# A change to a kernel

A Trainium2 kernel in raw Bass. Each change is traced through the code before it is run; then its result is given, and at the end why.

## The inputs

From the reference program:

~~~python
kernel_name = 'mk_flamingo_gated_d2_seqx_r8_9a86ac'
~~~

The reference program's inputs, by name, type and shape:

~~~text
x: float32 [4, 256, 256]
ctx_512: float32 [4, 256, 64]
g_xattn: float32 [2]
g_ffn: float32 [2]
L0_xattn_W0: float32 [8, 64, 32]
L0_xattn_a_self0: float32 [8, 32]
L0_xattn_a_neigh0: float32 [8, 32]
L0_xattn_b0: float32 [8, 32]
L0_xattn_W1: float32 [8, 256, 32]
L0_xattn_a_self1: float32 [8, 32]
L0_xattn_a_neigh1: float32 [8, 32]
L0_xattn_b1: float32 [8, 32]
L0_ffn_gate_w: float32 [704, 256]
L0_ffn_up_w: float32 [704, 256]
L0_ffn_down_w: float32 [256, 704]
L0_ffn_gate_s: float32 [704]
L0_ffn_up_s: float32 [704]
L0_ffn_down_s: float32 [256]
L1_xattn_Wq: float32 [64, 64]
L1_xattn_Wk: float32 [64, 64]
L1_xattn_gamma_raw: float32 []
L1_ffn_gate_w: float32 [8, 256]
L1_ffn_w1: float32 [8, 512, 256]
L1_ffn_w2: float32 [8, 256, 512]
L1_ffn_w3: float32 [8, 512, 256]
~~~

## The kernel

This version passes the check below. Parts that the changes do not touch are left out, as marked.

~~~python
from contextlib import ExitStack
import concourse.bass as bass
from concourse import mybir
F32, I32, U32, BF16 = mybir.dt.float32, mybir.dt.int32, mybir.dt.uint32, mybir.dt.bfloat16
ALU = mybir.AluOpType
ACT = mybir.ActivationFunctionType
AX = mybir.AxisListType
P = 128
B, N, C = 4, 256, 256
T = B * N // P
D = 64
H, FO = 8, 32
# ... lines 13 to 15 left out
FULL = INTER // P
TAIL = INTER - FULL * P
E, F = 8, 512
TOPK = max(1, int(N * 0.3))
ROUNDS = -(-TOPK // 8)
GUESS, AIM, SLOPES = 0.524, TOPK - 9, (100.0, 140.0)
HUGE = 2.0 ** 100
# ... lines 23 to 32 stand in the diff
EPS = 1e-5
BIG = 1e10
# ... lines 35 to 42 left out
def build(nc, x_in, ctx2_in, g_xattn, g_ffn, gamma, w0_in, w0T_in, b0_in, w1_in, w1T_in, a_in, b1_in,
          gw_in, uw_in, dw_in, gs_in, us_in, ds_in, wq_in, wk_in, rg_in, e1_in, e3_in, e2_in,
          out, force_general=False):
    xn3_dram = nc.dram_tensor("xn3_rows", [B * N, C], F32, kind="Internal").ap()
    f_dram = [nc.dram_tensor(f"graph_rows{b}", [N, C], F32, kind="Internal").ap() for b in range(B)]
    ctx = ExitStack()
    with ctx:
        def sb(name, shape, dt=F32):
            return ctx.enter_context(nc.sbuf_tensor(name, shape, dt))
        def sem(name):
            return ctx.enter_context(nc.semaphore(name))
        PS = ctx.enter_context(nc.psum_tensor("PS", [P, 8, 512], F32))
        ident = sb("ident", [P, P])
        ident16 = sb("ident16", [P, P], BF16)
        ones = sb("ones", [P, P])
        before = sb("before", [P, P])
        ones16 = sb("ones16", [P, P], BF16)
        before16 = sb("before16", [P, P], BF16)
# ... lines 61 to 70 stand in the diff
        node16 = sb("node16", [P, 2], BF16)
        x = sb("x", [P, T, C])
# ... lines 73 to 85 left out
        e1 = sb("e1", [P, E * 1024])
        e3 = sb("e3", [P, E * 1024])
        e2 = sb("e2", [P, E * 1024])
# ... lines 89 to 123 left out
        work = sb("work", [P, 2, N])
# ... lines 125 to 180 left out
        spare = sb("spare", [P, E])
        left = sb("left", [P, E])
# ... lines 183 to 197 stand in the diff
        sli = sb("sli", [P, 2 * T], I32)
        sji = sb("sji", [P, 2 * T], I32)
        spi = sb("spi", [P, 2 * T], I32)
# ... lines 201 to 203 left out
        RB = sb("RB", [P, 6, 2 * T, NL], BF16)
        PA = h0T[:, 0, 0:4 * P].bitcast(BF16).rearrange("p (t n) -> p t n", t=2 * HT)
        PB = h0T[:, 1, :].bitcast(BF16).rearrange("p (t n) -> p t n", t=2 * T)
        ids = [sb("ids_early", [P, E], U32), sb("ids_late", [P, NL], U32)]
        rest_ids = [sb("rest_early", [P, E]), sb("rest_late", [P, NL])]
# ... lines 209 to 214 stand in the diff
        hhT = [hT[:, 2 + q, :] for q in range(2)]
        xgT = [hT[:, 5, q * C:(q + 1) * C].rearrange("p (k n) -> p k n", k=2) for q in range(2)]
# ... lines 217 to 233 left out
        consts = sem("consts")
# ... lines 235 to 239 left out
        pool_passed = sem("pool_passed")
# ... lines 241 to 308 left out
        eoff_ready = sem("eoff_ready")
        blocks_ready = sem("blocks_ready")
        list_done = sem("list_done")
# ... lines 312 to 317 stand in the diff
        up1_done = sem("up1_done")
        up3_done = sem("up3_done")
        silu_ready = sem("silu_ready")
        gated = sem("gated")
        hhT_done = sem("hhT_done")
        hhT_copied = sem("hhT_copied")
        y_done = sem("y_done")
        y_scaled = sem("y_scaled")
        sidx_set = sem("sidx_set")
        scattered = sem("scattered")
# ... lines 328 to 335 left out
        TURN_BANK = (6, 7, 5, 7)
        KEPT_BANK = 6
        COUNT_BANK = (0, 5)
        LIST_AT = ((2, 0), (6, C), (7, 0), (5, 0))
        Y_BANK = 6
# ... lines 341 to 370 left out
        DVE_ORDER = [("split_bias", 0), ("hidden_elu", 0), ("hidden_elu", 1), ("top", 0), ("hot", 0), ("feat_elu", 0, 0), ("feat_elu", 0, 1),
# ... lines 372 to 383 left out
                     ("ids", 0), ("odds", 0), ("ffn_down", 2),
                     ("attn_stats", 2), ("ffn_down", 3), ("attn_stats", 3), ("attn_scale", 2), ("keep", 1),
                     ("attn_scale", 3), ("gate", 0), ("attn", 1), ("attn_out", 2), ("moe_stats", 2),
# ... lines 387 to 393 stand in the diff
                      ("gather", 0), ("gather", 1), ("gather", 2), ("gather", 3), ("attn_stats", 2), ("attn_stats", 3),
# ... lines 395 to 401 stand in the diff
        HEAD_STEPS = 12
        PRE_STEPS, MID_STEPS, POST_STEPS = 8, 7, 6
# ... lines 404 to 418 stand in the diff
            xv = x_in.rearrange("(t p) c -> p t c", p=P)
            sp.dma_start(ctx2[:, 0:N], ctx2_in[:, 0:N]).then_inc(ctx_loaded[0], 16)
            sp.dma_start(w0x[:, 0:H * FO], w0_in).then_inc(w0_loaded, 16)
            sp.dma_start(w1x[:, :, 0:H * FO], w1_in.rearrange("(k p) n -> p k n", p=P)).then_inc(w1_loaded, 16)
            sp.dma_start(x[:, 0:HT, :], xv[:, 0:HT, :]).then_inc(x_loaded[0], 16)
            sp.dma_start(ctx2[:, N:2 * N], ctx2_in[:, N:2 * N]).then_inc(ctx_loaded[1], 16)
            sp.dma_start(gates[:, 0:2], rows(g_xattn)).then_inc(gates_loaded, 16)
            sp.dma_start(gates[:, 2:4], rows(g_ffn)).then_inc(gates_loaded, 16)
            sp.dma_start(gates[:, 4:5], rows(gamma)).then_inc(gates_loaded, 16)
            sp.dma_start(x[:, HT:T, :], xv[:, HT:T, :]).then_inc(x_loaded[1], 16)
            def load_up(w, src):
                sp.dma_start(w[:, :, :], src.rearrange("(k p) n -> p k n", p=P)).then_inc(ffn_loaded, 16)
# ... lines 431 to 433 left out
            def load_weights(e, pieces):
                for w, src in pieces:
                    sp.dma_start(w[:, e * 1024:(e + 1) * 1024], src[e]).then_inc(experts_loaded[e], 16)
# ... lines 437 to 460 left out
            for p, (t, n) in enumerate(PARTS):
                if p == 2:
                    sp.wait_ge(ffn_u_done, 2 * FULL)
                    sp.wait_ge(ffn_g_done, 2 * IT)
                    for e in (5, 6):
                        load_weights(e, ((e1, e1_in), (e3, e3_in)))
                    sp.wait_ge(down_done, len(PARTS))
                    for e in (5, 6):
                        load_weights(e, ((e2, e2_in),))
                sp.wait_ge(x3_ready, p + 1)
                sp.dma_start(out.rearrange("(t p) c -> p t c", p=P)[:, t:t + n, :],
                             xr[:, t:t + n, :]).then_inc(out_stored[p], 16)
                sp.wait_ge(xn_ready, XT["turn_moe", p] + 1)
                sp.dma_start(xn3_dram.rearrange("(t p) c -> p t c", p=P)[:, t:t + n, :],
                             xn[:, t % HT:t % HT + n, :]).then_inc(rows_stored[p], 16)
# ... lines 476 to 481 stand in the diff
            def own(ins):
                done[0] += 1
                ins.then_inc(pool_done, 1)
                pool.wait_ge(pool_done, done[0])
            pool.memset(ones[:, :], 1.0).then_inc(ones_ready, 1)
            pool.memset(b1_rows[:, 0, :], 0.0).then_inc(b1_row_zero, 1)
            pool.iota(later_part[:, 1:2], [[0, 1]], base=0, channel_multiplier=1, allow_small_or_imprecise_dtypes=True).then_inc(b1_row_zero, 1)
            pool.memset(nhalf[:, :], -0.5).then_inc(consts, 1)
            pool.memset(one8[:, :], 1.0).then_inc(consts, 1)
            own(pool.memset(ident[:, :], 0.0))
            pool.affine_select(out=ident[:, :], in_=ident[:, :], compare_op=ALU.not_equal, fill=1.0,
                               base=0, pattern=[[-1, P]], channel_multiplier=1).then_inc(consts, 1)
            own(pool.memset(before[:, :], 1.0))
            pool.affine_select(out=before[:, :], in_=before[:, :], compare_op=ALU.is_gt, fill=0.0,
                               base=0, pattern=[[1, P]], channel_multiplier=-1).then_inc(consts, 1)
            pool.memset(ones16_bias[:, :], 1.0).then_inc(consts, 1)
# ... lines 498 to 509 stand in the diff
                pool.iota(token[:, 0, h * 2 * HT:(h + 1) * 2 * HT], [[0, 2], [P, HT]], base=h * HT * P - PAD,
                          channel_multiplier=0, **small).then_inc(consts, 1)
            pool.iota(token[:, 1, :], [[0, 2 * T]], base=0, channel_multiplier=1, **small).then_inc(consts, 1)
            pool.memset(dw[0:P - TAIL, FULL, :], 0.0).then_inc(consts, 1)
            pool.memset(hT[0:P - TAIL, FULL, :], 0.0).then_inc(consts, 1)
            pool.wait_ge(consts, 4)
            pool.tensor_copy(ident16[:, :], ident[:, :]).then_inc(consts, 1)
            pool.tensor_copy(before16[:, :], before[:, :]).then_inc(consts, 1)
            pool.memset(half_power[:, :], 0.5).then_inc(consts, 1)
            pool.memset(norms[:, :, :], 0.0).then_inc(consts, 1)
            own(pool.iota(node[:, :], [[P, 2]], base=0, channel_multiplier=1, **small))
            pool.tensor_copy(node16[:, :], node[:, :]).then_inc(consts, 1)
            pool.wait_ge(consts, CONSTS)
            bound = pool.to_reg(B * N - 1)
# ... lines 524 to 531 left out
            def spread(h):
                cols = slice(h * HT, (h + 1) * HT)
# ... lines 534 to 540 left out
            def gather_rows(b):
                pool.wait_ge(index_ready, b // 2 + 1)
                pool.wait_ge(feat_stored[b], 16)
                for t in range(2 * b, 2 * b + 2):
                    pool.sem_inc(pool_passed)
                    pool.indirect_dma_start(
                        out=picked[:, t, :], out_offset=None, in_=f_dram[b],
                        in_offset=bass.IndirectOffsetOnAxis(ap=gix[:, t:t + 1], axis=0),
                        bounds_check=last_node, oob_is_err=False).then_inc(row_picked[t], 16)
# ... lines 550 to 552 left out
            def gather(j):
                h, at = place(j)
                if j % E == 0:
                    pool.wait_ge(list_ready, h + 1)
                    wait_rows(h)
                if j in (0, HT):
                    pool.wait_ge(a2_ready, HT + j)
                if j >= E:
                    pool.wait_ge(xgT_done, j - E + 1)
                pool.sem_inc(pool_passed)
                pool.indirect_dma_start(
                    out=xg[j % E], out_offset=None, in_=xn3_dram[0:(HN, B * N)[h], :],
                    in_offset=bass.IndirectOffsetOnAxis(ap=ids[h][:, at:at + 1], axis=0),
                    bounds_check=(half_bound, bound)[h], oob_is_err=False).then_inc(gathered[j % E], 16)
            def scatter(j):
                h, at = place(j)
                if j == 0:
                    pool.wait_ge(out_stored[0], 16)
                    pool.wait_ge(out_stored[1], 16)
# ... lines 572 to 602 stand in the diff
                    deviations(name, *at)
                elif name == "hidden_low":
# ... lines 605 to 607 left out
                elif name == "gather_rows":
                    gather_rows(*at)
                elif name == "gather":
# ... lines 611 to 634 stand in the diff
            act.dma_start(b0[:, :], b0_in).then_inc(b0_loaded, 16)
            act.wait_ge(b1_row_zero, 2)
            act.dma_start(b1_rows[0:3, 0, :], b1_in.rearrange("h f -> (h f)").rearrange("(a n) -> a n", a=1).to_broadcast([3, C])).then_inc(b1_row_loaded, 16)
# ... lines 638 to 644 left out
            def mix_in(h):
                act.wait_ge(qk_done, 1)
                act.activation(mix, PS[:, 2, 0:D], copy).then_inc(qk_copied, 1)
# ... lines 648 to 652 left out
            def sims(h):
                for q in range(2 * h, 2 * h + 2):
                    act.wait_ge(sim_done, q + 1)
                    act.activation(sim[:, 2 * q:2 * q + 2, :],
                                   PS[:, SIM_BANK[q], :].rearrange("p (a n) -> p a n", a=2),
                                   copy, scale=1.0 / 16.0).then_inc(sim_copied, 1)
# ... lines 659 to 781 left out
            def copy_x_over(j, q):
                act.wait_ge(xgT_done, j + 1)
                act.activation(xgT[q], PS[:, 4, q * 256:(q + 1) * 256].rearrange("p (k n) -> p k n", k=2),
                               copy).then_inc(xgT_copied, 1)
            def copy_x(j):
                if j >= 2:
                    act.wait_ge(up3_done, j - 1)
                copy_x_over(j, j % 2)
            def silu_over(j, q):
                act.wait_ge(up1_done, j + 1)
                act.activation(th[:, q, :], PS[:, q, :], ACT.Silu).then_inc(silu_ready, 1)
            def silu(j):
                if j >= 2:
                    act.wait_ge(gated, j - 1)
                silu_over(j, j % 2)
            def copy_hhT(o, q):
                act.wait_ge(hhT_done, o + 1)
                act.activation(hhT[q], PS[:, 5, :], copy).then_inc(hhT_copied, 1)
            def scale_y(j):
                h, at = place(j)
# ... lines 802 to 815 stand in the diff
                         gates=gates_in, graph_check=graph_check, turn_ffn=turn_ffn, ffn_up=ffn_up, turn_moe=turn_moe)
# ... lines 817 to 841 stand in the diff
            def own(ins):
                done[0] += 1
                ins.then_inc(dve_done, 1)
                dve.wait_ge(dve_done, done[0])
            def mark(ins):
                done[0] += 1
                ins.then_inc(dve_done, 1)
                return done[0]
            def after(n):
                dve.wait_ge(dve_done, n)
# ... lines 852 to 1048 left out
            def index(h):
                cols = slice(h * HT, (h + 1) * HT)
                dve.wait_ge(composed, h + 1)
                dve.tensor_scalar(gix[:, cols], PS[:, HOT_BANK[h], 8:8 + HT], float(N - 1), None, ALU.min).then_inc(index_ready, 1)
# ... lines 1053 to 1263 left out
            def shares(h):
# ... lines 1265 to 1289 left out
                else:
                    for n in range(3):
                        for g in range(2):
                            cols = slice(g * 2 * HT, (g + 1) * 2 * HT)
# ... lines 1294 to 1296 left out
            def tokens(h):
                if h == 0:
                    for n in range(2):
# ... lines 1300 to 1306 stand in the diff
                                                token[:, n, :].unsqueeze(2).to_broadcast([P, 2 * T, NL]), ALU.mult)
                ins.then_inc(rh_ready, 1)
            def places(to, at, n):
# ... lines 1310 to 1324 left out
            def spare_slots(h):
# ... lines 1326 to 1331 left out
                own(dve.tensor_tensor(column[:, 0], slot[:, 0], iota_c[:, :].unsqueeze(2).to_broadcast([P, E, HT]), ALU.add))
            def ranks_late():
                read_tally(1)
# ... lines 1335 to 1346 stand in the diff
                                                   in1=base[:, :].unsqueeze(2).to_broadcast([P, E, HT]),
                                                   op0=ALU.is_ge, op1=ALU.mult)
# ... lines 1349 to 1366 left out
            def take_ids(h):
                n = (E, NL)[h]
                bank, col = LIST_AT[2 * h]
# ... lines 1370 to 1375 stand in the diff
                bank, col = LIST_AT[2 * h + 1]
                got = PS[:, bank, col:col + 3 * n]
                dve.wait_ge(list_done, 2 * h + 2)
                own(dve.tensor_copy(coef[h][:, :], got[:, 0:n]))
# ... lines 1380 to 1391 stand in the diff
                dve.tensor_tensor(hh[me], th[:, me, :], PS[:, 2 + me, :], ALU.mult).then_inc(gated, 1)
            def gate(j):
                if j >= 2:
                    dve.wait_ge(y_done, j - 1)
# ... lines 1396 to 1402 stand in the diff
            for stage in DVE_ORDER:
                name, *at = stage
# ... lines 1405 to 1417 stand in the diff
                for _ in range(n):
                    pe.matmul(PS[:, bank, 0:P], ones[:, :], ones[:, :], start=True, stop=True)
            def stay_warm(n, bank):
# ... lines 1421 to 1633 left out
            def count(h):
# ... lines 1635 to 1639 left out
                to = PS[:, COUNT_BANK[h], 0:E * (HT + 1)].rearrange("p (e t) -> p e t", e=E)
# ... lines 1641 to 1644 left out
            def block_list(v):
# ... lines 1646 to 1648 left out
                bank, col = LIST_AT[v]
# ... lines 1650 to 1655 left out
                for n in range(n_tokens):
                    if n % 4 == 0 and what == 0:
                        pe.wait_ge(ph_ready, (2 * h) + n // 4 + 1)
                    mm = pe.matmul(PS[:, bank, col:col + n_cols * n_blocks].rearrange("p (a b) -> p a b", a=n_cols),
                                   at[:, n, :], R[:, first:first + n_cols, n, :], start=(n == 0), stop=(n == n_tokens - 1))
                mm.then_inc(list_done, 1)
# ... lines 1662 to 1679 stand in the diff
                        mm = pe.matmul(PS[:, bank + q, f * P:(f + 1) * P], w[:, k * F + f * P:k * F + (f + 1) * P],
                                       xgT[q][:, k, :], start=(k == 0), stop=(k == 1))
                mm.then_inc(ready, 1)
            def up1(j):
                pe.wait_ge(xgT_copied, j + 1)
                if j >= 2:
                    pe.wait_ge(gated, j - 1)
                e = expert_of(j)
                if j < E:
                    pe.wait_ge(experts_loaded[e], 16 * 3)
                up(W1[e], 0, j % 2, up1_done)
            def up3(j):
                up(W3[expert_of(j)], 2, j % 2, up3_done)
            def down(j):
                q = j % 2
                pe.wait_ge(gated, j + 1)
                if j == 0:
                    pe.wait_ge(x3_ready, 3)
                if j >= 1:
                    pe.wait_ge(y_scaled, j)
                for f in range(F // P):
# ... lines 1701 to 1725 stand in the diff
                         turn_moe=turn_moe, router=router)
            pe.wait_ge(ones_ready, 1)
            open_clock_gate(WARM_UP, 7)
# ... lines 1729 to 1765 stand in the diff
    import concourse.bacc as bacc
# ... lines 1767 to 1769 left out
    def columns(v, at):
        last = np.zeros(P, v.dtype)
# ... lines 1772 to 1779 left out
    def expert(w, k):
        e, n, kp = w.shape
        return w.reshape(e, n, k, P).transpose(0, 3, 2, 1).reshape(e, P, k * n)
# ... lines 1783 to 1807 left out
~~~

## The check

Each version is built for the chip and then run in the instruction-level simulator with its race detector on. The run must end, and the outputs must be finite and agree with the reference within bounds. A version can fail by a data race, a semaphore race, a deadlock, NaN or inf, wrong values, a read of memory that it has not written, or a refusal by the build. The simulator fills memory that was never written with NaN and refuses most reads of bytes that still belong to an earlier tile.

## Change 1, to the kernel above

~~~diff
--- before.py
+++ after.py
@@ -23,10 +23,13 @@
 SLOTS = 2 * B * N
 EARLY = (0, 1, 2, 3, 4, 7, 5, 6)
 LATE = (1, 2, 3, 4, 5, 6, 7, 0)
-STATIC = 2 * E - 1
-OVER = 14
-NO = OVER + 2
+PACKS = (E + 5, E + 6)
+STATIC = 2 * E + len(PACKS)
+HALF = P // 2
+NH = 24
+NO = NH // 2
 NL = E + NO
+MOST = 6 * 2
 PAD = 4096
 HT = T // 2
 HN = HT * P
@@ -61,10 +64,11 @@
         ones16_bias = sb("ones16_bias", [P, P], BF16)
         iota_p = sb("iota_p", [P, P])
         iota_e = sb("iota_e", [P, E])
-        iota_q = sb("iota_q", [P, E])
+        iota_h = sb("iota_h", [P, MOST])
+        later_half = sb("later_half", [P, 1])
         iota_c = sb("iota_c", [P, E])
         iota_w = sb("iota_w", [P, E])
-        iota_b = sb("iota_b", [P, NL])
+        iota_b = sb("iota_b", [P, NH])
         token = sb("token", [P, 2, 2 * T])
         nhalf = sb("nhalf", [P, HT])
         node = sb("node", [P, 2])
@@ -183,15 +187,16 @@
         slot = sb("slot", [P, 2, E, HT])
         early = sb("early", [P, E, HT])
         column = sb("column", [P, 2, E, HT])
-        nb = sb("nb", [P, E, E - 2])
+        nb = sb("nb", [P, E, MOST])
         nblk = sb("nblk", [P, E])
         incl = sb("incl", [P, E])
         base = sb("base", [P, E])
         one8 = sb("one8", [P, E])
         ecmp = sb("ecmp", [P, 16, E])
         which = ecmp[:, :, :].rearrange("p a b -> p (a b)").rearrange("p (t n) -> p t n", t=T)
-        eblk = sb("eblk", [P, NO])
-        eoff = sb("eoff", [P, NO], I32)
+        ehalf = sb("ehalf", [P, NH, E])
+        eblk = sb("eblk", [P, NH])
+        eoff = sb("eoff", [P, NH], I32)
         blocks = sb("blocks", [P, 2], I32)
         past = sb("past", [P, 2, E, HT])
         slf = sb("slf", [P, 2 * T])
@@ -209,6 +214,11 @@
         coef = [sb("coef_early", [P, E]), sb("coef_late", [P, NL])]
         gidx = [sb(f"gidx{q}", [P, 1], U32) for q in range(2)]
         sidx = [sb(f"sidx{q}", [P, 1], U32) for q in range(2)]
+        pack_row = sb("pack_row", [P, 2])
+        pack_ids = sb("pack_ids", [P, 2], U32)
+        twice = sb("twice", [P, 2])
+        same = [work[:, p, :] for p in range(2)]
+        raw = [z[0][:, p * C:(p + 1) * C] for p in range(2)]
         xg = [sim[:, s, :] for s in range(E)]
         yv = [a2[:, s, :] for s in range(E)]
         hh = [hT[:, q, :] for q in range(2)]
@@ -312,6 +322,14 @@
         list_ready = sem("list_ready")
         coef_ready = sem("coef_ready")
         gidx_set = sem("gidx_set")
+        row_numbers = sem("row_numbers")
+        rows_spread = sem("rows_spread")
+        same_ready = sem("same_ready")
+        staged = [sem(f"staged{p}") for p in range(2)]
+        staged_more = [sem(f"staged_more{p}") for p in range(2)]
+        gathered_more = sem("gathered_more")
+        merge_done = sem("merge_done")
+        merged = sem("merged")
         gathered = [sem(f"gathered{s}") for s in range(E)]
         xgT_done = sem("xgT_done")
         xgT_copied = sem("xgT_copied")
@@ -387,7 +405,7 @@
                      ("attn_out", 3), ("moe_stats", 3), ("norm_moe", 2), ("spare", 0), ("norm_moe", 3), ("shares", 0), ("gate", 1),
                      ("choices", 2), ("coefs", 0), ("choices", 3), ("gate", 2),
                      ("onehots", 1), ("gate", 3), ("odds", 1), ("ranks", 1), ("gate", 4), ("tokens", 1), ("ids", 1), ("experts", 0),
-                     ("gate", 5), ("shares", 1), ("gate", 6), ("coefs", 1)]
+                     ("gate", 5), ("shares", 1), ("gate", 6), ("coefs", 1), ("gate", 7), ("same", 0)]
         POOL_ORDER = [("hidden_low", 0), ("hidden_low", 1), ("gather_rows", 0), ("gather_rows", 1), ("norm_var", 0), ("norm_var", 1), ("gather_rows", 2), ("spread", 0), ("spread", 1),
                       ("gather_rows", 3), ("norm_var", 2), ("norm_var", 3),
                       ("attn_stats", 0), ("attn_stats", 1), ("moe_stats", 0), ("moe_stats", 1),
@@ -395,7 +413,9 @@
                       ("gather", 4), ("gather", 5), ("gather", 6), ("gather", 7), ("moe_stats", 2), ("moe_stats", 3),
                       ("scatter", 0), ("scatter", 1), ("scatter", 2), ("scatter", 3), ("gather", 8), ("scatter", 4), ("gather", 9),
                       ("scatter", 5), ("gather", 10), ("scatter", 6), ("gather", 11), ("scatter", 7), ("gather", 12), ("scatter", 8),
-                      ("gather", 13), ("gather", 14)]
+                      ("gather", 13), ("scatter", 9), ("gather", 14), ("scatter", 10), ("gather", 15), ("scatter", 11),
+                      ("gather", 16), ("scatter", 12), ("gather", 17), ("scatter", 13), ("scatter", 14), ("scatter", 15),
+                      ("scatter", 16), ("scatter", 17)]
         order = lambda steps, names: {step: n for n, step in enumerate(s for s in steps if s[0] in names)}
         LN = order(DVE_ORDER, ("norm_var", "attn_stats", "moe_stats"))
         XT = order(PE_ORDER, ("turn_ffn", "turn_moe"))
@@ -404,15 +424,22 @@
         BATCH_STEPS = PRE_STEPS + MID_STEPS + POST_STEPS + 2 * H * HEAD_STEPS
         def pairs_in_use(engine):
             engine.wait_ge(blocks_ready, 1)
-            return engine.value_load(blocks[0:1, 1:2], min_val=0, max_val=OVER // 2)
+            return engine.value_load(blocks[0:1, 1:2], min_val=0, max_val=(NH - 1) // 4)
         def place(j):
             if j < E:
                 return 0, EARLY[j]
-            return 1, j - E
+            if j in PACKS:
+                return 1, E + PACKS.index(j)
+            return 1, j - E - (len(PACKS) if j > PACKS[-1] else 0)
         def expert_of(j):
-            return EARLY[j] if j < E else LATE[j - E]
+            h, at = place(j)
+            return LATE[at] if h else at
         def kept_in(j):
-            return j % E if j < STATIC else 1
+            return j % E
+        def staged_in(p):
+            return [slice(e * 1024, (e + 1) * 1024) for e in (LATE[2 * p], LATE[2 * p + 1])]
+        def freed_by(p):
+            return [E + 2 * p, E + 2 * p + 1]
         block = ctx.enter_context(nc.Block())
         @block.sync
         def _(sp):
@@ -476,6 +503,29 @@
             for p in range(len(PARTS)):
                 sp.wait_ge(out_stored[p], 16)
                 sp.wait_ge(rows_stored[p], 16)
+            def row_of(half):
+                return sp.value_load(eoff[0:1, half], min_val=0, max_val=(E - 1) * P)
+            def stage(w, src, cols, row, signal):
+                sp.dma_start(w[:, cols], src.rearrange("e p n -> (e p) n")[bass.ds(row, P), :]).then_inc(signal, 16)
+            sp.wait_ge(eoff_ready, 1)
+            for p in range(len(PACKS)):
+                for n in range(2):
+                    cols, free, row = staged_in(p)[n], freed_by(p)[n], row_of(slice(2 * p + n, 2 * p + n + 1))
+                    sp.wait_ge(up1_done, free + 1)
+                    stage(e1, e1_in, cols, row, staged[p])
+                    sp.wait_ge(up3_done, free + 1)
+                    stage(e3, e3_in, cols, row, staged[p])
+                    sp.wait_ge(y_done, free + 1)
+                    stage(e2, e2_in, cols, row, staged[p])
+            pairs = pairs_in_use(sp)
+            with sp.Fori(0, pairs) as i:
+                for q in range(2):
+                    v = i * 2 + q
+                    sp.wait_ge(y_done, v + (STATIC - 1))
+                    for n in range(2):
+                        row = row_of(bass.ds(v * 2 + (4 + n), 1))
+                        for w, src in ((e1, e1_in), (e3, e3_in), (e2, e2_in)):
+                            stage(w, src, staged_in(q)[n], row, staged_more[q])
         @block.gpsimd
         def _(pool):
             done = [0]
@@ -498,12 +548,14 @@
             small = dict(allow_small_or_imprecise_dtypes=True)
             pool.iota(iota_p[:, :], [[1, P]], base=0, channel_multiplier=0, **small).then_inc(consts, 1)
             pool.iota(iota_e[:, :], [[1, E]], base=0, channel_multiplier=0, **small).then_inc(consts, 1)
-            pool.iota(iota_q[:, :], [[P, E]], base=0, channel_multiplier=0, **small).then_inc(consts, 1)
+            pool.iota(iota_h[:, :], [[HALF, MOST]], base=P, channel_multiplier=0, **small).then_inc(consts, 1)
+            own(pool.memset(later_half[:, :], 0.0))
+            own(pool.memset(later_half[HALF:P, :], float(PAD)))
             own(pool.iota(iota_w[:, :], [[-P, E]], base=E * P, channel_multiplier=0, **small))
             pool.memset(iota_w[:, 0:1], 0.0).then_inc(consts, 1)
             own(pool.iota(iota_c[:, :], [[P, E]], base=-P, channel_multiplier=0, **small))
             pool.memset(iota_c[:, 0:1], float((E - 1) * P)).then_inc(consts, 1)
-            pool.iota(iota_b[:, :], [[1, NL]], base=0, channel_multiplier=0, **small).then_inc(consts, 1)
+            pool.iota(iota_b[:, :], [[1, NH]], base=0, channel_multiplier=0, **small).then_inc(consts, 1)
             pool.memset(Os[:, :, :, :], 0.0).then_inc(consts, 1)
             pool.memset(ones16[:, :], 1.0).then_inc(consts, 1)
             for h in range(2):
@@ -572,31 +624,20 @@
                 if j == E:
                     pool.wait_ge(out_stored[2], 16)
                     pool.wait_ge(out_stored[3], 16)
-                pool.wait_ge(y_scaled, j + 1)
+                rows_to = ids[h][:, at:at + 1]
+                if j in PACKS:
+                    p = PACKS.index(j)
+                    rows_to = pack_ids[:, p:p + 1]
+                    pool.wait_ge(same_ready, 1)
+                    pool.wait_ge(merged, p + 1)
+                else:
+                    pool.wait_ge(y_scaled, j + 1)
                 if j:
                     pool.wait_ge(scattered, 16 * j)
                 pool.sem_inc(pool_passed)
                 pool.indirect_dma_start(
-                    out=out, out_offset=bass.IndirectOffsetOnAxis(ap=ids[h][:, at:at + 1], axis=0),
+                    out=out, out_offset=bass.IndirectOffsetOnAxis(ap=rows_to, axis=0),
                     in_=yv[kept_in(j)], in_offset=None,
-                    bounds_check=bound, oob_is_err=False, compute_op=ALU.add).then_inc(scattered, 16)
-            def gather_over(v, q):
-                pool.tensor_copy(gidx[q][:, :], ids[1][:, bass.ds(v + E, 1)]).then_inc(gidx_set, 1)
-                pool.wait_ge(gidx_set, v + 1)
-                pool.sem_inc(pool_passed)
-                pool.indirect_dma_start(
-                    out=xg[q], out_offset=None, in_=xn3_dram,
-                    in_offset=bass.IndirectOffsetOnAxis(ap=gidx[q][:, 0:1], axis=0),
-                    bounds_check=bound, oob_is_err=False).then_inc(gathered[q], 16)
-            def scatter_over(v, q):
-                pool.tensor_copy(sidx[q][:, :], ids[1][:, bass.ds(v + E, 1)]).then_inc(sidx_set, 1)
-                pool.wait_ge(sidx_set, v + 2)
-                pool.wait_ge(y_scaled, v + (STATIC + 2))
-                pool.wait_ge(scattered, v * 16 + 16 * (STATIC + 1))
-                pool.sem_inc(pool_passed)
-                pool.indirect_dma_start(
-                    out=out, out_offset=bass.IndirectOffsetOnAxis(ap=sidx[q][:, 0:1], axis=0),
-                    in_=yv[q], in_offset=None,
                     bounds_check=bound, oob_is_err=False, compute_op=ALU.add).then_inc(scattered, 16)
             for name, *at in POOL_ORDER:
                 if (name, *at) in LN:
@@ -611,24 +652,38 @@
                     gather(*at)
                 elif name == "scatter":
                     scatter(*at)
-            gather(STATIC)
-            for v in range(2):
-                pool.wait_ge(xgT_done, E + v + 1)
-                gather_over(v, v)
-            for j in range(E + 1, STATIC):
-                scatter(j)
             pairs = pairs_in_use(pool)
             with pool.Fori(0, pairs) as i:
                 for q in range(2):
                     v = i * 2 + q
-                    pool.wait_ge(xgT_done, v + (STATIC + 2))
-                    pool.wait_ge(gathered[q], i * 16 + 16 * 3)
-                    gather_over(v + 2, q)
-                    scatter_over(v - 1, 1 - q)
-            scatter_over(pairs * 2 - 1, 1)
-            pool.wait_ge(scattered, pairs * 32 + 16 * (STATIC + 1))
-            for q in range(2):
-                pool.wait_ge(gathered[q], pairs * 16 + 16 * 3)
+                    column = ids[1][:, bass.ds(v + (E + 2), 1)]
+                    pool.tensor_copy(gidx[0][:, :], column).then_inc(gidx_set, 1)
+                    for n in range(2):
+                        pool.tensor_copy(sidx[n][:, :], column).then_inc(gidx_set, 1)
+                    pool.wait_ge(gidx_set, v * 3 + 3)
+                    pool.wait_ge(xgT_done, v + STATIC)
+                    pool.sem_inc(pool_passed)
+                    pool.indirect_dma_start(
+                        out=xg[q], out_offset=None, in_=xn3_dram,
+                        in_offset=bass.IndirectOffsetOnAxis(ap=gidx[0][:, 0:1], axis=0),
+                        bounds_check=bound, oob_is_err=False).then_inc(gathered_more, 16)
+                    pool.sem_inc(pool_passed)
+                    pool.memset(sidx[0][HALF:P, :], PAD).then_inc(sidx_set, 1)
+                    pool.wait_ge(sidx_set, v * 2 + 1)
+                    pool.sem_inc(pool_passed)
+                    pool.memset(sidx[1][0:HALF, :], PAD).then_inc(sidx_set, 1)
+                    pool.wait_ge(sidx_set, v * 2 + 2)
+                    pool.wait_ge(y_scaled, v + (STATIC + 1))
+                    for n in range(2):
+                        pool.wait_ge(scattered, v * 32 + (16 * STATIC + 16 * n))
+                        pool.sem_inc(pool_passed)
+                        pool.indirect_dma_start(
+                            out=out, out_offset=bass.IndirectOffsetOnAxis(ap=sidx[n][:, 0:1], axis=0),
+                            in_=yv[q], in_offset=None,
+                            bounds_check=bound, oob_is_err=False, compute_op=ALU.add).then_inc(scattered, 16)
+                    pool.wait_ge(scattered, v * 32 + (16 * STATIC + 32))
+                    pool.wait_ge(gathered_more, v * 16 + 16)
+            pool.wait_ge(scattered, pairs * 64 + 16 * STATIC)
         @block.scalar
         def _(act):
             copy = ACT.Copy
@@ -802,14 +857,17 @@
                 if at == place(h * E)[1]:
                     act.wait_ge(coef_ready, h + 1)
                 act.wait_ge(y_done, j + 1)
-                if j >= E:
-                    act.wait_ge(scattered, 16 * (j - E + 1 if j < STATIC else 10))
-                act.activation(yv[kept_in(j)], PS[:, Y_BANK, (j % 2) * C:(j % 2 + 1) * C], copy,
+                to = yv[kept_in(j)]
+                if j in PACKS:
+                    to = raw[PACKS.index(j)]
+                elif j >= E:
+                    act.wait_ge(scattered, 16 * (j - E + 1))
+                act.activation(to, PS[:, Y_BANK, (j % 2) * C:(j % 2 + 1) * C], copy,
                                scale=coef[h][:, at:at + 1]).then_inc(y_scaled, 1)
-            def scale_y_over(j, q):
-                act.wait_ge(y_done, j + 1)
-                act.activation(yv[q], PS[:, Y_BANK, q * C:(q + 1) * C], copy, scale=coef[1][:, bass.ds(j - E, 1)])\
-                   .then_inc(y_scaled, 1)
+            def copy_merged(p):
+                act.wait_ge(merge_done, p + 1)
+                act.wait_ge(scattered, 16 * (PACKS[p] - E + 1))
+                act.activation(yv[kept_in(PACKS[p])], PS[:, 7, p * C:(p + 1) * C], copy).then_inc(merged, 1)
             steps = dict(mix=mix_in, queries=queries, sims=sims, count=count, weights=weights, sigmoids=sigmoids,
                          sum_x=sum_x, sum_ctx=sum_ctx, sum_hidden=sum_hidden, hot=graph_hot, choice=choice,
                          hidden=hidden, feat=graph_feat, attn_scale=attn_scale, norm_moe=norm_moe, odds=odds, copy_x=copy_x, silu=silu, scale_y=scale_y,
@@ -817,25 +875,28 @@
             for name, *at in ACT_ORDER:
                 if name in steps:
                     steps[name](*at)
-            for j in range(7, STATIC + 1):
-                silu(j)
-                copy_x(j + 1)
-                scale_y(j - 1)
+            for j in range(7, STATIC + 2):
+                if j < STATIC:
+                    silu(j)
+                if j - 1 in PACKS:
+                    copy_hhT(PACKS.index(j - 1), (j - 1) % 2)
+                if j - 2 in PACKS:
+                    copy_merged(PACKS.index(j - 2))
+                if j + 1 < STATIC:
+                    copy_x(j + 1)
+                if j <= STATIC:
+                    scale_y(j - 1)
             pairs = pairs_in_use(act)
             with act.Fori(0, pairs) as i:
                 for q in range(2):
-                    j = i * 2 + (STATIC + 1 + q)
-                    act.wait_ge(gated, j - 1)
-                    silu_over(j, q)
-                    copy_hhT(i * 2 + q, 1 - q)
-                    act.wait_ge(up3_done, j)
-                    copy_x_over(j + 1, 1 - q)
-                    act.wait_ge(scattered, i * 32 + 16 * (STATIC + q - 1))
-                    scale_y_over(j - 1, 1 - q)
-            copy_hhT(pairs * 2, 1)
-            last = pairs * 2 + STATIC
-            act.wait_ge(scattered, pairs * 32 + 16 * (STATIC - 1))
-            scale_y_over(last, 1)
+                    v = i * 2 + q
+                    copy_x_over(v + STATIC, q)
+                    silu_over(v + STATIC, q)
+                    copy_hhT(v + len(PACKS), q)
+                    act.wait_ge(scattered, v * 32 + 16 * STATIC)
+                    act.wait_ge(y_done, v + (STATIC + 1))
+                    act.activation(yv[q], PS[:, Y_BANK, q * C:(q + 1) * C], copy, scale=coef[1][:, bass.ds(v + (E + 2), 1)])\
+                       .then_inc(y_scaled, 1)
         @block.vector
         def _(dve):
             done = [0]
@@ -1300,7 +1361,7 @@
                         ins = dve.tensor_tensor(RA[:, n], by_choice(O, 0),
                                                 token[:, n, 0:2 * HT].unsqueeze(2).to_broadcast([P, 2 * HT, E]), ALU.mult)
                 else:
-                    own(dve.tensor_tensor(RB[:, 0], iota_b[:, :].unsqueeze(1).to_broadcast([P, 2 * T, NL]),
+                    own(dve.tensor_tensor(RB[:, 0], iota_b[:, 0:NL].unsqueeze(1).to_broadcast([P, 2 * T, NL]),
                                           sjf[:, :].unsqueeze(2).to_broadcast([P, 2 * T, NL]), ALU.is_equal))
                     for n in range(2):
                         ins = dve.tensor_tensor(RB[:, 1 + n], RB[:, 0],
@@ -1335,12 +1396,12 @@
                 own(dve.tensor_tensor(slot[:, 1], tally[:, 1, :, 0:HT], spare[:, :].unsqueeze(2).to_broadcast([P, E, HT]), ALU.add))
                 dve.tensor_tensor(column[:, 1], slot[:, 1], iota_c[:, :].unsqueeze(2).to_broadcast([P, E, HT]), ALU.add)
                 own(dve.tensor_tensor(left[:, :], spare[:, :], tally[:, 1, :, HT], ALU.add))
-                own(dve.tensor_tensor(nb[:, :, :], left[:, :].unsqueeze(2).to_broadcast([P, E, E - 2]),
-                                      iota_q[:, 1:E - 1].unsqueeze(1).to_broadcast([P, E, E - 2]), ALU.is_gt))
+                own(dve.tensor_tensor(nb[:, :, :], left[:, :].unsqueeze(2).to_broadcast([P, E, MOST]),
+                                      iota_h[:, :].unsqueeze(1).to_broadcast([P, E, MOST]), ALU.is_gt))
                 own(dve.tensor_reduce(nblk[:, :], nb[:, :, :], AX.X, ALU.add))
                 own(dve.tensor_tensor_scan(incl[:, :], one8[:, :], nblk[:, :], 0.0, ALU.mult, ALU.add))
                 own(dve.tensor_tensor(base[:, :], incl[:, :], nblk[:, :], ALU.subtract))
-                own(dve.scalar_tensor_tensor(out=base[:, :], in0=base[:, :], scalar=float(P), in1=iota_w[:, :],
+                own(dve.scalar_tensor_tensor(out=base[:, :], in0=base[:, :], scalar=float(HALF), in1=iota_w[:, :],
                                              op0=ALU.mult, op1=ALU.add))
                 for g in range(2):
                     ins = dve.scalar_tensor_tensor(out=past[:, g], in0=slot[:, g], scalar=float(P),
@@ -1370,6 +1431,8 @@
                 got = PS[:, bank, col:col + 2 * n]
                 dve.wait_ge(list_done, 2 * h + 1)
                 own(dve.tensor_scalar(rest_ids[h][:, :], got[:, 0:n], float(PAD), None, ALU.add))
+                if h == 1:
+                    dve.tensor_tensor(pack_row[:, :], rest_ids[h][:, E:E + 2], got[:, n + E:n + E + 2], ALU.add)
                 dve.tensor_tensor(ids[h][:, :], rest_ids[h][:, :], got[:, n:2 * n], ALU.add).then_inc(list_ready, 1)
             def coefs(h):
                 n = (E, NL)[h]
@@ -1380,12 +1443,26 @@
                 own(dve.tensor_tensor(coef[h][:, :], coef[h][:, :], got[:, n:2 * n], ALU.add))
                 dve.tensor_tensor(coef[h][:, :], coef[h][:, :], got[:, 2 * n:3 * n], ALU.add).then_inc(coef_ready, 1)
             def experts(h):
-                own(dve.tensor_tensor(ecmp[:, 0:NO, :], iota_b[:, 0:NO].unsqueeze(2).to_broadcast([P, NO, E]),
-                                      incl[:, :].unsqueeze(1).to_broadcast([P, NO, E]), ALU.is_gt))
-                own(dve.tensor_reduce(eblk[:, :], ecmp[:, 0:NO, :], AX.X, ALU.add))
-                dve.tensor_scalar(eoff[:, :], eblk[:, :], float(E - 1), 1024.0, ALU.min, ALU.mult).then_inc(eoff_ready, 1)
-                own(dve.tensor_scalar(blocks[:, 0:1], incl[:, E - 1:E], 1.0, None, ALU.add))
-                dve.tensor_scalar(blocks[:, 1:2], blocks[:, 0:1], 1, None, ALU.logical_shift_right).then_inc(blocks_ready, 1)
+                own(dve.tensor_tensor(ehalf[:, :, :], iota_b[:, :].unsqueeze(2).to_broadcast([P, NH, E]),
+                                      incl[:, :].unsqueeze(1).to_broadcast([P, NH, E]), ALU.is_ge))
+                own(dve.tensor_reduce(eblk[:, :], ehalf[:, :, :], AX.X, ALU.add))
+                dve.tensor_scalar(eoff[:, :], eblk[:, :], float(E - 1), float(P), ALU.min, ALU.mult).then_inc(eoff_ready, 1)
+                own(dve.tensor_scalar(blocks[:, 0:1], incl[:, E - 1:E], 1.0, -1.0, ALU.max, ALU.add))
+                dve.tensor_scalar(blocks[:, 1:2], blocks[:, 0:1], 2, None, ALU.logical_shift_right).then_inc(blocks_ready, 1)
+            def same_rows(h):
+                dve.wait_ge(list_ready, 2)
+                for p in range(len(PACKS)):
+                    ins = dve.tensor_scalar(same[p][:, 0:P], ident[:, :], pack_row[:, p:p + 1], None, ALU.mult)
+                ins.then_inc(row_numbers, 1)
+                for p in range(len(PACKS)):
+                    dve.wait_ge(rows_spread, 1)
+                    n = mark(dve.tensor_scalar(same[p][:, P:2 * P], PS[:, 7, p * P:(p + 1) * P], pack_row[:, p:p + 1], None, ALU.is_equal))
+                after(n)
+                for p in range(len(PACKS)):
+                    n = mark(dve.tensor_reduce(twice[:, p:p + 1], same[p][:, P:P + HALF], AX.X, ALU.max))
+                after(n)
+                own(dve.tensor_scalar(twice[:, :], twice[:, :], later_half[:, 0:1], None, ALU.mult))
+                dve.tensor_tensor(pack_ids[:, :], pack_row[:, :], twice[:, :], ALU.add).then_inc(same_ready, 1)
             def gate_block(j, me):
                 dve.wait_ge(silu_ready, j + 1)
                 dve.wait_ge(up3_done, j + 1)
@@ -1396,7 +1473,7 @@
                 gate_block(j, j % 2)
             steps = dict(split_bias=split_bias, onehots=onehots, odds=odds, shares=shares, tokens=tokens, ranks=ranks, spare=spare_slots, ids=take_ids,
                          coefs=coefs, experts=experts, gate=gate, top=top_rows, hot=hot_rows, lead=lead_check, flag=graph_flag, add_graph=add_graph, spread=spread, guess=guess_rows,
-                         move=move, keep=keep, attn_scale=attn_scale, attn_out=attn_out, scales=scales, index=index, scale_down=scale_down,
+                         move=move, keep=keep, same=same_rows, attn_scale=attn_scale, attn_out=attn_out, scales=scales, index=index, scale_down=scale_down,
                          hidden_elu=hidden_elu, feat_elu=feat_elu, graph_check=graph_check, norm_var=norm_var,
                          norm_ffn=norm_ffn, ffn_up=ffn_up, ffn_down=ffn_down, attn_stats=attn_stats, attn=attn, moe_stats=moe_stats, norm_moe=norm_moe,
                          choices=choices)
@@ -1405,13 +1482,11 @@
                 if name in steps:
                     steps[name](*at)
                 search(FILL.get(stage, 0))
-            for j in range(7, STATIC + 1):
+            for j in range(8, STATIC):
                 gate(j)
             with dve.Fori(0, pairs_in_use(dve)) as i:
                 for q in range(2):
-                    j = i * 2 + (STATIC + 1 + q)
-                    dve.wait_ge(y_done, j - 1)
-                    gate_block(j, q)
+                    gate_block(i * 2 + (STATIC + q), q)
         @block.tensor
         def _(pe):
             def open_clock_gate(n, bank):
@@ -1662,18 +1737,16 @@
             W1 = [e1[:, e * 1024:(e + 1) * 1024] for e in range(E)]
             W3 = [e3[:, e * 1024:(e + 1) * 1024] for e in range(E)]
             W2 = [e2[:, e * 1024:(e + 1) * 1024] for e in range(E)]
-            def turn_x_over(j, q, s, gathers):
-                pe.wait_ge(gathered[s], gathers)
-                for k in range(2):
-                    mm = pe.transpose(PS[:, 4, q * 256 + k * P:q * 256 + (k + 1) * P], xg[s][:, k * P:(k + 1) * P],
-                                      ident[:, :])
-                mm.then_inc(xgT_done, 1)
             def turn_x(j):
                 if j == 0:
                     pe.wait_ge(down_read, 3)
                 if j >= 1:
                     pe.wait_ge(xgT_copied, j)
-                turn_x_over(j, j % 2, j % E, 16 * (j // E + 1))
+                pe.wait_ge(gathered[j % E], 16 * (j // E + 1))
+                for k in range(2):
+                    mm = pe.transpose(PS[:, 4, (j % 2) * 256 + k * P:(j % 2) * 256 + (k + 1) * P], xg[j % E][:, k * P:(k + 1) * P],
+                                      ident[:, :])
+                mm.then_inc(xgT_done, 1)
             def up(w, bank, q, ready):
                 for f in range(F // P):
                     for k in range(2):
@@ -1701,25 +1774,38 @@
                     mm = pe.matmul(PS[:, Y_BANK, q * C:(q + 1) * C], hh[q][:, f * P:(f + 1) * P],
                                    W2[expert_of(j)][:, f * C:(f + 1) * C], start=(f == 0), stop=(f == F // P - 1))
                 mm.then_inc(y_done, 1)
-            def up_over(w, bank, q, at, ready):
+            def up_pack(w, bank, q, p, ready):
+                a, b = staged_in(p)
                 for k in range(2):
-                    mm = pe.matmul(PS[:, bank + q, :], xgT[q][:, k, :], w[:, bass.ds(at + k * F, F)],
-                                   start=(k == 0), stop=(k == 1))
+                    for n, cols in enumerate((a, b)):
+                        half_of = slice(n * HALF, (n + 1) * HALF)
+                        mm = pe.matmul(PS[half_of, bank + q, :], xgT[q][:, k, half_of], w[:, cols][:, k * F:(k + 1) * F],
+                                       start=(k == 0), stop=(k == 1))
                 mm.then_inc(ready, 1)
-            def turn_h_over(j, q):
+            def turn_h(j, q):
                 pe.wait_ge(gated, j + 1)
                 for k in range(4):
                     mm = pe.transpose(PS[:, 5, k * P:(k + 1) * P], hh[q][:, k * P:(k + 1) * P], ident[:, :])
                 mm.then_inc(hhT_done, 1)
-            def down_over(o, q, at):
+            def down_pack(j, o, q, p):
                 pe.wait_ge(hhT_copied, o + 1)
-                pe.wait_ge(y_scaled, o + STATIC)
+                pe.wait_ge(y_scaled, j)
+                a, b = staged_in(p)
                 for k in range(4):
-                    mm = pe.matmul(PS[:, Y_BANK, q * C:(q + 1) * C], hhT[q][:, k * P:(k + 1) * P],
-                                   e2[:, bass.ds(at + k * C, C)], start=(k == 0), stop=(k == 3))
+                    for n, cols in enumerate((a, b)):
+                        half_of = slice(n * HALF, (n + 1) * HALF)
+                        mm = pe.matmul(PS[half_of, Y_BANK, q * C:(q + 1) * C], hhT[q][:, k * P + n * HALF:k * P + (n + 1) * HALF],
+                                       e2[:, cols][:, k * C:(k + 1) * C], start=(k == 0), stop=(k == 3))
                 mm.then_inc(y_done, 1)
-            def expert(o):
-                return pe.value_load(eoff[0:1, bass.ds(o, 1)], min_val=0, max_val=(E - 1) * 1024)
+            def spread_rows(h):
+                pe.wait_ge(row_numbers, 1)
+                for p in range(len(PACKS)):
+                    mm = pe.matmul(PS[:, 7, p * P:(p + 1) * P], ones[:, :], same[p][:, 0:P], start=True, stop=True)
+                mm.then_inc(rows_spread, 1)
+            def merge(p):
+                pe.wait_ge(y_scaled, PACKS[p] + 1)
+                pe.wait_ge(same_ready, 1)
+                pe.matmul(PS[:, 7, p * C:(p + 1) * C], same[p][:, P:2 * P], raw[p], start=True, stop=True).then_inc(merge_done, 1)
             steps = dict(count=count, list=block_list, turn_x=turn_x, up1=up1, up3=up3, down=down, mix=mix_weights, queries=queries, sims=sims, weights=weights, hidden=hidden, feat=graph_feat,
                          hot=graph_hot, choice=choice, compose=compose, stay_warm=stay_warm,
                          flag=graph_flag, graph_check=graph_check, turn_ffn=turn_ffn, ffn_up=ffn_up, ffn_down=ffn_down, lost=lost, kept=kept,
@@ -1729,37 +1815,50 @@
             for name, *at in PE_ORDER:
                 if name in steps:
                     steps[name](*at)
-            for j in range(7, STATIC):
-                up1(j)
+            for j in range(7, STATIC + 2):
+                if j in PACKS:
+                    p = PACKS.index(j)
+                    pe.wait_ge(xgT_copied, j + 1)
+                    pe.wait_ge(gated, j - 1)
+                    pe.wait_ge(staged[p], 16 * 6)
+                    up_pack(e1, 0, j % 2, p, up1_done)
+                elif j < STATIC:
+                    up1(j)
                 if j == 7:
                     block_list(3)
-                turn_x(j + 1)
-                up3(j)
-                down(j - 1)
-            pe.wait_ge(eoff_ready, 1)
-            pe.wait_ge(coef_ready, 2)
-            pe.wait_ge(xgT_copied, STATIC + 1)
-            pe.wait_ge(gated, STATIC - 1)
-            up_over(e1, 0, 1, 0, up1_done)
-            turn_x_over(STATIC + 1, 0, 0, 16 * 3)
-            up_over(e3, 2, 1, 0, up3_done)
-            down(STATIC - 1)
+                if j == 9:
+                    spread_rows(0)
+                if j - 1 in PACKS:
+                    if j - 1 == PACKS[0]:
+                        pe.wait_ge(coef_ready, 2)
+                    turn_h(j - 1, (j - 1) % 2)
+                if j - 2 in PACKS:
+                    merge(PACKS.index(j - 2))
+                if j + 1 < STATIC:
+                    turn_x(j + 1)
+                if j in PACKS:
+                    up_pack(e3, 2, j % 2, p, up3_done)
+                elif j < STATIC:
+                    up3(j)
+                if j - 1 in PACKS:
+                    down_pack(j - 1, PACKS.index(j - 1), (j - 1) % 2, PACKS.index(j - 1))
+                elif j <= STATIC:
+                    down(j - 1)
             pairs = pairs_in_use(pe)
             with pe.Fori(0, pairs) as i:
                 for q in range(2):
                     v = i * 2 + q
-                    j = v + (STATIC + 1)
-                    at = expert(v + 1)
-                    pe.wait_ge(xgT_copied, v + (STATIC + 2))
-                    pe.wait_ge(gated, v + STATIC)
-                    up_over(e1, 0, q, at, up1_done)
-                    turn_h_over(v + STATIC, 1 - q)
-                    turn_x_over(j + 1, 1 - q, 1 - q, i * 16 + 16 * (3 + q))
-                    up_over(e3, 2, q, at, up3_done)
-                    last = expert(v)
-                    down_over(v, 1 - q, last)
-            turn_h_over(pairs * 2 + STATIC, 1)
-            down_over(pairs * 2, 1, expert(pairs * 2))
+                    pe.wait_ge(gathered_more, v * 16 + 16)
+                    pe.wait_ge(y_scaled, v + STATIC)
+                    for k in range(2):
+                        mm = pe.transpose(PS[:, 4, q * 256 + k * P:q * 256 + (k + 1) * P], xg[q][:, k * P:(k + 1) * P], ident[:, :])
+                    mm.then_inc(xgT_done, 1)
+                    pe.wait_ge(staged_more[q], i * 96 + 96)
+                    pe.wait_ge(xgT_copied, v + (STATIC + 1))
+                    up_pack(e1, 0, q, q, up1_done)
+                    up_pack(e3, 2, q, q, up3_done)
+                    turn_h(v + STATIC, q)
+                    down_pack(v + STATIC, v + len(PACKS), q, q)
 _OUT = "out_0_dram"
 def kernel(**inputs):
     import numpy as np
~~~

### Trace

1. The diff, hunk by hunk.
   - Constants: `PACKS` = (13, 14), `STATIC` = 18, `HALF` = 64, `NH` = 24, `NO` = 12, `NL` = 20 (was 24), `MOST` = 12.
   - Buffers: `iota_h`, `later_half`, wider `nb`, `ehalf`, `eblk`/`eoff` of 24, `pack_row`, `pack_ids`, `twice`; views `same` on `work` and `raw` on `z[0]`. Ten semaphores.
   - Orders: DVE gains `("gate", 7), ("same", 0)`; Pool gains gathers to 17 and scatters to 17.
   - Helpers: `pairs_in_use`, `place`, `expert_of`, `kept_in`, `staged_in`, `freed_by`.
   - SP: stages expert weights over used slots of `e1`, `e3`, `e2`, statically and in a loop.
   - Pool: constants, pack scatter, new loop. ACT: `raw`, `copy_merged`, new loop.
   - DVE: half-block counts, `pack_row`, `experts`, `same_rows`, shorter loop.
   - PE: `up_pack`, `turn_h`, `down_pack`, `spread_rows` and `merge` (bank 7), new loop.

2. Half-block arithmetic. `nb` compares `left` with 128, 192, ..., 832. The late half has 512 tokens, and an expert carries at most 512 - 128 = 384 over, so `left` is at most 896 and 12 columns suffice; two such experts give 24 = `NH`. `base` is 64·before + 1024 - 128e, and `column` is slot + 128(e-1), so slot 128+x lands at 1024 + 64·before + x. Expert 0 gives 128+x+896+64·before, the same. `eblk[n]` counts experts with incl <= n, which is the owner of half n. The old `is_gt` had block 0 as expert 0's ordinary block; that is now static column 7, so `is_ge` fits.

3. Loop count. (max(H,1)-1)>>2: H=4 gives 0 and H=5 gives 1. Two static packs hold 4 halves and each trip holds 4. At most 23>>2 = 5, the declared `max_val`. At v=9 the list column is 19 (NL is 20) and the `eoff` indices are 22 and 23. In bounds.

4. Places. j=8..12 give columns 0..4; 13, 14 give 8, 9; 15..17 give 5..7. `expert_of(13)` would index past `LATE`, but packs go to `up_pack`/`down_pack`, never `up1`/`down`. Closed.

5. Staging. Pack 0 overwrites experts 1 and 2, pack 1 experts 3 and 4, whose last users are j=8..11; j=12 and 15..17 use 5, 6, 7, 0. SP waits `up1_done`, `up3_done` and `y_done` at `free + 1`, so the reads are over. `pe.wait_ge(staged[p], 16 * 6)` needs all six DMAs; a full total is safe. PE at j=13 needs y_done 10, reached at j=10; at j=14 it needs 12, reached at j=12. In the loop, v=2 waits y_done 19, which is v=0's `down_pack`. The wait `i * 96 + 96` matches six DMAs per trip. Row offset `eoff` is expert·128, at most 896, and 896+128 = 1024 rows. In bounds.

6. Is `pack_row` complete when read? Its instruction carries no increment, but the following `ids` instruction carries `list_ready`, and `same_rows` waits `list_ready` 2 first. The Trainium skill's PSUM page calls the VectorE queue strict FIFO and says engine-attached updates fire on completion. It has one PSUM input. Closed.

7. `same_rows` and deadlock. DVE runs gate 7, then writes the diagonals and waits `rows_spread`. PE gives that at j=9 after `up1(9)`, which needs gated 8, already supplied by gate 7. No cycle. Gate 8 follows, and `up1(10)` waits for gated 9.

8. Bank 7. List 2 was read by `take_ids(1)` before `row_numbers`, so `spread_rows` comes after that read. DVE reads after `rows_spread`; `merge` waits `same_ready`. Could `merge(1)` write while ACT reads `merge(0)`? `merge(1)` waits y_scaled 15, that is `scale_y(14)`, which ACT issues at j=15 after `copy_merged(0)`. ACT completes in order, so no conflict.

9. Duplicates. A token may occur once per half. `same[j,i]` is row equality; the merged product sums both into each copy, and `twice` adds 4096 to the later copy when a first-half column matches. Empty slots have id 4096 and fall out of bounds. Later copies are dropped, which avoids the repeated scatter index that the Trainium skill's DMA page warns of. Loop blocks use two masked scatters with a `scattered` wait between them.

10. Half-column matmuls. Outputs start at partitions 0 and 64 with M=64. Two accumulation groups are open in one bank, each starting its own. The skill's PSUM page makes groups in different quadrants independent. `up_pack` yields tokens on partitions; `turn_h` transposes each 128 of F, and `down_pack` uses `e2` columns k·C, consistent.

11. Bank 5 and `hhT`. `turn_h(13)` waits `coef_ready` 2, so list 3 is read. `turn_h(14)` comes after `down_pack(13)` waited hhT_copied 1. ACT's copy into `hhT[q]` waits a transpose issued after the old `down_pack`. Closed.

12. Static chain at j=14 and 15. PE j=14: up, `turn_h(13)` on gated 14, `turn_x(15)`, up3, `down_pack(13)`. Gate 13 needs up3_done 14 (PE j=13) and y_done 12. ACT j=14: silu, `copy_hhT(0)`, copy_x 15, scale_y 13 into `raw[0]`. PE j=15 `merge(0)` needs y_scaled 14, given there. `copy_merged(0)` needs scattered 96, scatter 5, earlier in Pool's order. Scatter 13 waits merged 1. Gather 17 sits behind scatter 12 (y_scaled 13). `scale_y(15)` needs scattered 128, scatter 7. No cycle.

13. Dynamic loop, v=0: Pool waits xgT_done 18 and gathers into `xg[0]`; PE waits gathered_more 16 and y_scaled 18, transposes; ACT copies to count 19; PE waits 19, ups, gated 19, transposes h, down. ACT scales after scattered 288 and y_done 19. Pool waits y_scaled 19, then scattered 288 and 304. At v=1: 320 and 336; the last total is 288 + 64·pairs. The dropped waits in `gate_block` and `silu_over` are covered by PE's y_scaled wait, which implies every earlier down, gate and silu. `gidx`/`sidx` rewrites follow waits on both DMA semaphores; 3 copies per v match `v * 3 + 3`, 2 memsets match `v * 2 + 2`.

14. Constants and space. `iota_h` replaces `iota_q` in the `consts` count; `later_half` uses `own`, before later increments. `ehalf` adds 768 bytes, `nb` 192, and `RB` loses 768; growth is about 250 bytes. The width of `z[0]` and the last readers of `z[0]` and `work` stand in omitted lines; the uses come late, after the routing that depends on earlier stages, and nothing printed contradicts them.

15. Weighing. No fault survives. The riskiest access is the shared bank 7, closed by `pe.wait_ge(y_scaled, PACKS[p] + 1)` together with ACT's order. The remaining doubt is the unseen extent of `z[0]` and the unseen readers of `z[0]` and `work`. The forecast is a pass.

Verdict before the run: it passes the check (chance of passing: 79 in 100).

### Result

The version passed the check. It also gave the right result on a Trainium2 chip.

## Why change 1 passed

A near version failed with a semaphore race:

~~~text
SemaphoreRace: PE (I-3608) waits for semaphore $231 staged_more >= 96, which can be met by SP (I-250) (incremented it to 16), SP (I-251) (incremented it to 32), SP (I-252) (incremented it to 48), SP (I-272) (incremented it to 64), SP (I-273) (incremented it to 80), SP (I-274) (incremented it to 96) and also by SP (I-301) (incremented it to 112), SP (I-302) (incremented it to 128), SP (I-303) (incremented it to 144), SP (I-323) (incremented it to 160), SP (I-324) (incremented it to 176), SP (I-325) (incremented it to 192): on hardware the wait may pass after either.
~~~

From that version to this one:

~~~diff
--- before.py
+++ after.py
@@ -327,5 +327,5 @@
         same_ready = sem("same_ready")
         staged = [sem(f"staged{p}") for p in range(2)]
-        staged_more = sem("staged_more")
+        staged_more = [sem(f"staged_more{p}") for p in range(2)]
         gathered_more = sem("gathered_more")
         merge_done = sem("merge_done")
@@ -526,5 +526,5 @@
                         row = row_of(bass.ds(v * 2 + (4 + n), 1))
                         for w, src in ((e1, e1_in), (e3, e3_in), (e2, e2_in)):
-                            stage(w, src, staged_in(q)[n], row, staged_more)
+                            stage(w, src, staged_in(q)[n], row, staged_more[q])
         @block.gpsimd
         def _(pool):
@@ -1854,5 +1854,5 @@
                         mm = pe.transpose(PS[:, 4, q * 256 + k * P:q * 256 + (k + 1) * P], xg[q][:, k * P:(k + 1) * P], ident[:, :])
                     mm.then_inc(xgT_done, 1)
-                    pe.wait_ge(staged_more, v * 96 + 96)
+                    pe.wait_ge(staged_more[q], i * 96 + 96)
                     pe.wait_ge(xgT_copied, v + (STATIC + 1))
                     up_pack(e1, 0, q, q, up1_done)
~~~

The change could most easily have broken at the semaphore of the loop's weight loads. SP's block v waits only `sp.wait_ge(y_done, v + (STATIC - 1))`: 17 for v=0 and 18 for v=1. The static part supplies both counts, so v=1's six loads may be in flight before PE has passed v=0's wait.

The near version put both blocks on one `staged_more`. Its message shows PE waiting for 96, with six SP increments running to 16..96 and six more to 112..192; by those totals they are likely v=0's and v=1's loads. The Trainium skill's DMA page gives the rule: DMAs finish independently, and two in flight on one semaphore can fill each other's count.

Here `staged_more[q]` separates even and odd v, and PE waits `i * 96 + 96`: two experts times three weights times 16 is 96. On one semaphore the next block is v+2, whose loads wait for y_done v+19. That is the increment of v's own `down_pack`, which PE issues after passing its `staged_more[q]` wait. The wait therefore always asks for the full total of everything issued on its semaphore. The same y_done wait keeps v+2's loads from overwriting weights that v still reads. The chip run also gave the right result.

The trace in hindsight. The forecast was right. Step 5 decided it: "In the loop, v=2 waits y_done 19, which is v=0's `down_pack`", together with six DMAs of 16 making `i * 96 + 96`. It did not ask whether v=0's and v=1's loads overlap, which they may (waits 17 and 18), and step 15 named bank 7 as the riskiest access instead. Step 14 rested on left-out lines for the extent of `z[0]` and the readers of `z[0]` and `work`; the passing check settles that doubt for the simulator, and the right result on the chip agrees.

To carry over. When a loop stages DMA loads into alternating buffers, check whether the next buffer's loads may start before the consumer's wait on the current one and before the current one's loads have completed. If they may, and the consumer waits for the current buffer's count and not for the full total in flight, give each buffer its own semaphore, and its next loads must wait for an increment that follows that consumer's wait.
